# A change to a kernel

A Trainium2 kernel in raw Bass. Each change is traced through the code before it is run; then its result is given, and at the end why.

## The inputs

The reference program's inputs, by name, type and shape:

~~~text
L0_attn_hidden_states: float32 [1, 1024, 512]
L0_attn_up_w: float32 [128, 512]
L0_attn_gate_w: float32 [128, 512]
L0_attn_local_point: float32 [128]
L0_attn_local_approx_output: float32 [512, 128]
L0_attn_fuse_weight: float32 [512, 128, 6]
L0_attn_discount_factor: float32 [6]
L0_attn_ffn_gate_w: float32 [1248, 512]
L0_attn_ffn_up_w: float32 [1248, 512]
L0_attn_ffn_down_w: float32 [512, 1248]
L0_ffn_router_w: float32 [8, 512]
L0_ffn_router_b: float32 [8]
L0_ffn_A: float32 [8, 16, 512]
L0_ffn_Bm: float32 [8, 512, 16]
L1_attn_Wq: float32 [512, 512]
L1_attn_bq: float32 [512]
L1_attn_Wk: float32 [512, 512]
L1_attn_bk: float32 [512]
L1_attn_Wv: float32 [512, 512]
L1_attn_bv: float32 [512]
L1_attn_Wo: float32 [512, 512]
L1_attn_bo: float32 [512]
L1_ffn_base_W: float32 [512, 512]
L1_ffn_base_b: float32 [512]
L1_ffn_router_W: float32 [15, 512]
L1_ffn_router_b: float32 [15]
L1_ffn_A: float32 [8, 16, 512]
L1_ffn_B: float32 [8, 512, 16]
L1_ffn_expert_map: int32 [15]
~~~

## The kernel

This version passes the check below. Parts that the changes do not touch are left out, as marked.

~~~python
from contextlib import ExitStack
import numpy as np
import concourse.bass as bass
from concourse import mybir
F32 = mybir.dt.float32
F32R = mybir.dt.float32r
BF16 = mybir.dt.bfloat16
I32 = mybir.dt.int32
ALU = mybir.AluOpType
ACT = mybir.ActivationFunctionType
AX = mybir.AxisListType
P = 128
TOK, D = 1024, 512
KD = D // P
NT = TOK // P
HALF = TOK // 2
# ... lines 17 to 23 left out
NE = 8
# ... lines 25 to 27 left out
ROUTES = 2 * NE - 1
ROUTES_PAD = 16
HEADS, HD = 32, 16
# ... lines 31 to 37 stand in the diff
RESIDENT = ["lora_a", "lora_b"]
for _c in range(7):
# ... lines 40 to 42 left out
def weight_items():
    items, arrays = [], []
    def add(dest, name):
        if name not in arrays:
            arrays.append(name)
        items.append((dest, name))
    for half in range(2):
        add("ring", "gate_up")
        for c in range(FC):
# ... lines 52 to 65 stand in the diff
ITEMS, ARRAYS = weight_items()
def lay_out_weights(w):
# ... lines 68 to 74 left out
    at = {name: n for n, name in enumerate(ARRAYS)}
# ... lines 76 to 118 left out
NPROB = 8
VEC_POINT, VEC_ROUTER0, VEC_ROUTER1, VEC_Q, VEC_K = 0, 1, 2, 3, 3 + KD
VECS = VEC_K + KD
def psum_users():
    users = [("x", 0), ("x", 1)]
    for half in range(2):
        users += [("s", half), ("f", half * FC), ("l", half)]
        for c in range(1, FC):
# ... lines 127 to 134 stand in the diff
    for g in range(GROUPS):
        for s in range(STEPS):
            for hh in range(GH):
                for kind, k, part in extras(g, s, hh):
# ... lines 139 to 144 left out
                    if part == parts - 1 and parts > 1:
                        held = None
    return users
X_AFTER = (3, 4)
# ... lines 149 to 164 stand in the diff
        work = sum(u // GH + 1 for u in range(UNITS))
        n, done = 0, 0
        passed = 0
        for place in places:
            passed += step_width(place[1])
            while n < UNITS and done * total < passed * work:
                plan.setdefault(place, []).append(("max", g * UNITS + n, 0))
                done += n // GH + 1
                n += 1
# ... lines 174 to 189 stand in the diff
    return todo
def finished(g, s):
    return [(kind, k) for hh in range(GH) for kind, k, part in extras(g, s, hh) if part == PARTS.get(kind, 1) - 1]
USERS = psum_users()
USER_AT = {u: n for n, (u, _) in enumerate(USERS)}
def build(nc, stream, router1, x_in, vec, bias_rows, discount, expert_map, heads_dram, max_dram, u_dram, out):
    nodes = ExitStack()
    with nodes:
        def sem(name):
            return nodes.enter_context(nc.semaphore(name))
        def sb(stack, name, shape, dt=F32):
            return stack.enter_context(nc.sbuf_tensor(name, shape, dt))
        ident = sb(nodes, "ident", [P, P])
        causal = sb(nodes, "causal", [P, NT * P], BF16)
        x_sb = sb(nodes, "x_sb", [P, NT, D])
        xt_hi = sb(nodes, "xt_hi", [P, KD, TOK], F32R)
        xt_lo = sb(nodes, "xt_lo", [P, KD, TOK], F32R)
        stage = sb(nodes, "stage", [P, 2, SLOT])
        ring_hi = sb(nodes, "ring_hi", [P, 2, SLOT], F32R)
        ring_lo = sb(nodes, "ring_lo", [P, 2, SLOT], F32R)
# ... lines 210 to 216 left out
        logit = sb(nodes, "logit", [P, NT, ROUTES_PAD])
        prob = sb(nodes, "prob", [P, NT, ROUTES_PAD])
# ... lines 219 to 232 left out
        with block0:
# ... lines 234 to 245 left out
            term_f = sb(block0, "term_f", [P, 2, HALF])
            lora_h = sb(block0, "lora_h", [P, HALF])
            gate_x = sb(block0, "gate_x", [P, HT, NE, RANK])
            lgt = sb(block0, "lgt", [P, HALF])
# ... lines 250 to 257 stand in the diff
        probs = sb(block1, "probs", [P, NPROB, HALF])
        u_sb = sb(block1, "u_sb", [P, 2, HALF])
        u_all = sb(block1, "u_all", [P, TOK])
        den_all = sb(block1, "den_all", [P, TOK])
        maxcol = sb(block1, "maxcol", [P, 2, GH, NT])
# ... lines 263 to 266 left out
        lgt1 = probs[0:ROUTES_PAD, 0:2, :].rearrange("p a n -> p (a n)")
# ... lines 268 to 272 left out
        bank = [nodes.enter_context(nc.psum_tensor(f"bank{n}", [P, 512], F32)) for n in range(4)]
        S = {name: sem(name) for name in (
# ... lines 275 to 279 left out
            "lgt_ready l_a_ready lora_h_ready logit_ready exp_ready gate_ready l_b_ready hw_f_ready hw_hi_ready l_free "
            "out_ready out_free bias_landed rw_ready hw1_ready "
            "q_ready q_hi q_free k_ready k_hi k_free r_ready r_free a_ready a_free lt_ready w_ready w_free "
            "v_done v_free y_done y_free "
# ... lines 284 to 291 stand in the diff
            n = USER_AT[user]
            before = [u for u, at in USERS[:n] if at == USERS[n][1]]
            if not before:
                return None
            kind, k = before[-1]
# ... lines 297 to 301 left out
        def wait_slot(pe, user):
            f = freed(user)
            if f is not None:
                pe.wait_ge(*f)
        item_at, ring_at = {}, {}
        for n, (dest, name) in enumerate(ITEMS):
            item_at[(name, sum(1 for d, m in ITEMS[:n] if m == name))] = n
            if dest == "ring":
                ring_at[n] = len(ring_at)
        def ring_of(name, half=0):
# ... lines 312 to 318 stand in the diff
            if name == "gate_up":
# ... lines 320 to 327 stand in the diff
            if dest == "ring":
                r = ring_at[n] % 2
                return ring_hi[:, r, :], ring_lo[:, r, :]
            if dest == "resident":
                c = int(name[3:])
                return tuple(t[:, 2 * c:2 * c + 2, :].rearrange("p a n -> p (a n)") for t in (res_hi, res_lo))
            i = int(dest[-1])
# ... lines 335 to 346 stand in the diff
        block = nodes.enter_context(nc.Block())
        @block.sync
        def _(sp):
            def weights(n):
                if n >= 2:
                    sp.wait_ge(S["w_lo"], n - 1)
                sp.dma_start(stage[:, n % 2, :], stream[ARRAYS.index(ITEMS[n][1])]).then_inc(S[f"w_landed{n % 2}"], 16)
            sp.dma_start(x_sb[:, 0, :], x_in[0]).then_inc(S["x_landed0"], 16)
            sp.dma_start(x_sb[:, 1, :], x_in[1]).then_inc(S["x_landed1"], 16)
            weights(0)
# ... lines 357 to 386 stand in the diff
                sp.dma_start(bass.AP(first.tensor, first.offset, [[P, GH * NT], [GH * TOK, 2], [1, P]]),
# ... lines 388 to 397 stand in the diff
                sp.wait_ge(S["u_free"], e + 1)
                if e == 0:
                    sp.wait_ge(S["y_biased"], NT)
                if g % 2 == 0 and g > 0:
                    sp.wait_ge(S["attn_lo_ready"], 2 * (g // 2 - 1) + half + 1)
                sp.dma_start(u_dram[e], u_sb[:, e % 2, :]).then_inc(S[f"u_stored{half}"], 16)
                sp.wait_ge(S[f"u_stored{half}"], 16 * (g + 1))
                to = (slice(GH * HD * (g % 2), GH * HD * (g % 2 + 1)), slice(half * HALF, (half + 1) * HALF))
                for dst, row, step in ((u_all, 0, HALF), (den_all, HD, 0)):
# ... lines 407 to 424 stand in the diff
                    for name in LOAD_AT.get((g, s), []):
# ... lines 426 to 435 stand in the diff
                sp.wait_ge(S["out_sb_ready"], t + 1)
                sp.dma_start(out[t], x_sb[:, t, :]).then_inc(S["stored"], 16)
            sp.wait_ge(S["stored"], 16 * NT)
        @block.gpsimd
        def _(pool):
            pool.memset(ident[:], 0.0).then_inc(S["ident_ready"], 1)
# ... lines 442 to 445 left out
            pool.memset(prob[:], -1.0).then_inc(S["const_ready"], 1)
# ... lines 447 to 452 left out
            pool.affine_select(out=causal[:, (NT - 1) * P:], in_=causal[:, (NT - 1) * P:], compare_op=ALU.is_ge,
                               fill=MASKED, base=0, pattern=[[-1, P]], channel_multiplier=1
                               ).then_inc(S["const_ready"], 1)
            pool.iota(expert_id[:], pattern=[[1, NE]], base=0, channel_multiplier=0,
                      allow_small_or_imprecise_dtypes=True).then_inc(S["const_ready"], 1)
# ... lines 458 to 473 stand in the diff
                        b = GH * (STEPS * g + s)
                        pool.wait_ge(S["exp_done"], b + GH)
                        part = probs[:, b % NPROB:b % NPROB + GH, 0:P]
                        pool.affine_select(out=part, in_=part, compare_op=ALU.is_ge, fill=0.0, base=0,
# ... lines 478 to 480 left out
        def _(act):
            def split_hi(n):
                dest, name = ITEMS[n]
# ... lines 484 to 493 stand in the diff
                t = HT * (quad % 2)
# ... lines 495 to 515 left out
            act.activation(ratio[:], disc[:], ACT.Exp).then_inc(S["ratio_ready"], 1)
# ... lines 517 to 523 left out
            for half in range(2):
                term(half, 0)
                for c in range(FC):
# ... lines 527 to 542 left out
                    act.activation(silu[0:m, :], slot_of(("f", k))[0:m, 0, :], ACT.Silu).then_inc(S["silu_ready"], 1)
# ... lines 544 to 547 left out
                    if c == 0:
# ... lines 549 to 552 left out
                        act.wait_ge(S["logit_ready"], half + 1)
                        act.activation(prob[:, 0:HT, 0:NE], logit[:, 0:HT, 0:NE], ACT.Exp).then_inc(S["exp_ready"], 1)
# ... lines 555 to 558 left out
                    if c in X_AFTER:
                        turned_hi(2 + 2 * half + X_AFTER.index(c))
                    if c == FC - 1:
# ... lines 562 to 578 stand in the diff
                act.wait_ge(S["m_ready"], g + 1)
                if g >= 2:
                    act.wait_ge(S["negm_stored"], 16 * (g - 1))
                act.activation(negm[:, g % 2, 0, :], slot_of(("m", g))[0:GH * NT, 0, 0:P], ACT.Copy, scale=-1.0
                               ).then_inc(S["m_hi"], 1)
            def take_u(g, half):
                e = 2 * g + half
                act.wait_ge(S["pv_done"], STEPS * g + HT + NT * half)
                if g >= 1:
                    act.wait_ge(S[f"u_stored{half}"], 16 * g)
                act.activation(u_sb[:, e % 2, :], bank[3][:], ACT.Copy).then_inc(S["u_free"], 1)
# ... lines 590 to 614 stand in the diff
                        take_u(g, 0)
                    if s == LAG and g > 0:
                        take_u(g - 1, 1)
                    n = HALF - max(0, P * j - HALF * half)
                    for hh in range(GH):
# ... lines 620 to 622 left out
                            act.wait_ge(S["pv_done"], (b - NPROB) // GH + 1)
# ... lines 624 to 631 stand in the diff
                        attn_split_hi(*DIVIDE_AT[g, s])
                    for name in SPLIT_AT.get((g, s), []):
                        split_hi(item_at[(name, 0)])
# ... lines 635 to 638 left out
        def _(pe):
            def product(out_ap, a, b, start, stop):
                pe.matmul(out_ap, a[0], b[0], start=start, stop=False)
                pe.matmul(out_ap, a[0], b[1], start=False, stop=False)
                return pe.matmul(out_ap, a[1], b[0], start=False, stop=stop)
            xt = (xt_hi, xt_lo)
# ... lines 645 to 653 left out
            def from_xt(dst, w, m0, m1, tok0, n, last_sem=None):
                for k in range(KD):
                    last = product(dst, (w[0][:, k, m0:m1], w[1][:, k, m0:m1]),
                                   (xt_hi[:, k, tok0:tok0 + n], xt_lo[:, k, tok0:tok0 + n]), k == 0, k == KD - 1)
                return last
            def weight(name, half=0):
                n, hi, lo = ring_of(name, half)
                pe.wait_ge(S["w_lo"], n + 1)
                return tuple(t.rearrange("p (k m) -> p k m", k=KD) for t in (hi, lo))
# ... lines 663 to 665 left out
            for half in range(2):
# ... lines 667 to 672 left out
                from_xt(ps[:, 1, :], w, P, 2 * P, tok0, HALF).then_inc(S["s_ready"], 1)
# ... lines 674 to 680 left out
                def down(c):
                    k = half * FC + c
                    pe.wait_ge(S["f_free"], k + 1)
                    pe.wait_ge(S["w_lo"], res_item(f"down{c}") + 1)
                    if c == 0 and half == 1:
                        pe.wait_ge(S["out_free"], HT)
# ... lines 687 to 691 left out
                for c in range(FC):
# ... lines 693 to 698 left out
                    from_xt(ps[0:mu, 1, :], w, P, P + mu, tok0, HALF).then_inc(S["f_ready"], 1)
                    if c == 0:
                        wait_slot(pe, ("l", half))
                        pe.wait_ge(S["w_lo"], res_item("lora_a") + 1)
# ... lines 703 to 727 left out
                        out_products((hw_hi, hw_lo), "lora_b", None)
# ... lines 729 to 754 stand in the diff
            b1 = (hi1[:, D:], lo1[:, D:])
# ... lines 756 to 779 stand in the diff
                wait_slot(pe, ("m", g))
# ... lines 781 to 825 stand in the diff
                    pe.wait_ge(S["v_free"], NT)
# ... lines 827 to 834 stand in the diff
                half, j = QSTEPS[s]
                c0 = max(0, P * j - HALF * half)
# ... lines 837 to 850 left out
            for g in range(GROUPS):
                for s in range(STEPS):
                    for hh in range(GH):
                        score(g, s, hh)
                        for kind, u, part in extras(g, s, hh):
                            if kind == "max":
# ... lines 857 to 864 stand in the diff
                                    pe.wait_ge(S["w_lo"], len(ITEMS))
                                    wait_slot(pe, ("o", u))
                                out_project(2 * u + part // (KD - 1), part % (KD - 1))
# ... lines 868 to 872 left out
            pe.wait_ge(S["exp_done"], GH * STEPS * GROUPS)
            pe.wait_ge(S["u_free"], 2 * GROUPS)
# ... lines 875 to 877 left out
            for t in range(NT):
                pe.wait_ge(S["attn_lo_ready"], 2 * (KD - 1) + t // HT + 1)
                out_project(t, KD - 1).then_inc(S["o_ready"], 1)
        @block.vector
        def _(dve):
# ... lines 883 to 887 left out
            def split_lo(n):
                dve.wait_ge(S["w_hi"], n + 1)
                hi, lo = destination(n)
                dve.tensor_tensor(lo, stage[:, n % 2, :], hi.bitcast(F32), ALU.subtract).then_inc(S["w_lo"], 1)
            def statistics(quad):
                t0 = HT * (quad % 2)
                for t in range(t0, t0 + HT):
                    if quad >= 2:
                        dve.wait_ge(S["out_free"], (quad - 1) * HT)
# ... lines 897 to 907 left out
            def normalize(q):
                dst = xn if q < 6 else xn1
# ... lines 910 to 915 left out
            def turned_lo(q):
                t = 2 * (q % 4) * P
                dve.wait_ge(S["xt_hi_ready"], q + 1)
                for n in range(2):
                    at = (slice(None), slice(None), slice(t + n * P, t + (n + 1) * P))
# ... lines 921 to 925 left out
            def route(n_tok, routes, e):
# ... lines 927 to 930 left out
                dve.tensor_tensor(logit[:, 0:n_tok, 0:routes], src,
                                  wide(rowmax[:, 0:n_tok], (1, n_tok), (0, routes)), ALU.subtract
                                  ).then_inc(S["logit_ready"], 1)
                dve.wait_ge(S["exp_ready"], e + 1)
# ... lines 935 to 988 left out
            def take_out(half):
                for t in range(HT):
                    dve.tensor_tensor(x_sb[:, half * HT + t, :], bank[t][:, :], x_sb[:, half * HT + t, :], ALU.add
                                      ).then_inc(S["out_free"], 1)
            for half in range(2):
# ... lines 994 to 1007 left out
                for c in range(FC):
# ... lines 1009 to 1051 left out
                            normalize(q + 1)
                    if c == FC - 1:
# ... lines 1054 to 1060 stand in the diff
            invert_std(3)
            normalize(6)
# ... lines 1063 to 1068 left out
                              ).then_inc(S["rw_ready"], 1)
            dve.wait_ge(S["const_ready"], 5)
# ... lines 1071 to 1091 stand in the diff
                prod = hw_f1[:, t * NE * ROUTES:(t + 1) * NE * ROUTES].rearrange(
                    "p (e n) -> p e n", e=NE)
                last = dve.tensor_tensor(prod, wide(chosen[:, t, 0:ROUTES], (0, NE), (1, ROUTES)), onehot[:], ALU.mult)
            then(last)
# ... lines 1096 to 1103 stand in the diff
                              ).then_inc(S["w_free"], 1)
            dve.wait_ge(S["hw_hi_ready"], 3)
# ... lines 1106 to 1112 stand in the diff
                dve.wait_ge(S["max_ready"], u + 1)
                if g >= 2 and u % UNITS == 0:
# ... lines 1115 to 1121 stand in the diff
                                         negm[:, g % 2, 0, :].bitcast(F32), ALU.mult, ALU.subtract
                                         ).then_inc(S["m_free"], 1)
            def divide(m, half):
                k = 2 * m + half
                at = slice(half * HALF, (half + 1) * HALF)
                dve.wait_ge(S[f"u_landed{half}"], 32 * (2 * m + 2))
                then(dve.reciprocal(den_all[:, at], den_all[:, at]))
                dve.tensor_tensor(u_all[:, at], u_all[:, at], den_all[:, at], ALU.mult).then_inc(S["attn_f"], 1)
            def attn_split_lo(m, half):
                k = 2 * m + half
                at = slice(half * HALF, (half + 1) * HALF)
                dve.wait_ge(S["attn_hi_ready"], k + 1)
# ... lines 1134 to 1156 stand in the diff
                        divide(*DIVIDE_AT[g, s])
                        attn_split_lo(*DIVIDE_AT[g, s])
                    for name in SPLIT_AT.get((g, s), []):
# ... lines 1160 to 1163 left out
            dve.wait_ge(S["y_biased"], NT)
            for t in range(NT):
                dve.wait_ge(S["o_ready"], t + 1)
                dve.tensor_tensor(x_sb[:, t, :], o_bank(t), x_sb[:, t, :], ALU.add).then_inc(S["out_sb_ready"], 1)
def kernel(**inputs):
# ... lines 1169 to 1184 left out
    nc = bacc.Bacc("TRN2", target_bir_lowering=False, num_devices=1)
# ... lines 1186 to 1192 stand in the diff
    result = run_bass_kernel_spmd(nc, [{f"in_{n}": a for n, a in arrays.items()}], core_ids=[0])
    return result.results[0]["out_y"].reshape(1, TOK, D)
~~~

## The check

Each version is built for the chip and then run in the instruction-level simulator with its race detector on. The run must end, and the outputs must be finite and agree with the reference within bounds. A version can fail by a data race, a semaphore race, a deadlock, NaN or inf, wrong values, a read of memory that it has not written, or a refusal by the build. The simulator fills memory that was never written with NaN and refuses most reads of bytes that still belong to an earlier tile.

## Change 1, to the kernel above

~~~diff
--- before.py
+++ after.py
@@ -31,7 +31,9 @@
 GH = 4
 GROUPS = HEADS // GH
 QK_ROWS = 3 * HD
-ST_ROWS = QK_ROWS + 2
+SIDE = 64
+DOT_ROWS = SIDE + QK_ROWS
+ST_ROWS = DOT_ROWS + 2
 EPS = 1e-5
 MASKED = -1.0e30
 SLOT = 1024
@@ -52,14 +54,13 @@
             add("ring", f"ffn{c}")
             if half == 0:
                 add("resident", f"res{c}")
-    add("ring", "qk0")
+    for m in range(KD):
+        add("ring", f"qk{m}")
     add("ring", "lora1")
     for n in range(2):
         add(f"v{n}", f"wv{n}")
     for n in range(2):
         add(f"base{n}", f"base{n}")
-    for m in range(1, KD):
-        add("ring", f"qk{m}")
     for n in range(2):
         add(f"wo{n}", f"wo{n}")
     return items, arrays
@@ -127,8 +128,10 @@
             users.append(("f", half * FC + c))
             if c in X_AFTER:
                 users.append(("x", 2 + 2 * half + X_AFTER.index(c)))
-    users += [("x", 6), ("x", 7), ("q", 0), ("k", 0), ("r", 0), ("a", 0), ("q", 1), ("k", 1), ("w", 0)]
-    users += [("max", u) for u in range(UNITS)] + [("m", 0)]
+    users += [("x", 6), ("x", 7), ("r", 0)] + [(which, m) for m in range(KD) for which in ("q", "k")]
+    users += [("a", 0), ("w", 0)]
+    for g in range(2):
+        users += [("max", g * UNITS + u) for u in range(UNITS)] + [("m", g)]
     users = [(user, n % 2) for n, user in enumerate(users)]
     held = None
     last = users[-1][1]
@@ -149,16 +152,16 @@
 QSTEPS = [(0, j) for j in range(HT)] + [(1, j) for j in range(NT)]
 STEPS = len(QSTEPS)
 UNITS = GH * NT
-MAX_LEAD = 3
-MAX_END = 8
-PARTS = {"q": 8, "k": 8, "o": 6}
+MAX_START = 3
+MAX_END = 2
+PARTS = {"o": 6}
 def step_width(s):
     half, j = QSTEPS[s]
     return HALF - max(0, P * j - HALF * half)
 def max_plan():
     plan = {}
-    for g in range(1, GROUPS):
-        first = STEPS * (g - 1) - (MAX_LEAD if g > 1 else 0)
+    for g in range(2, GROUPS):
+        first = STEPS * (g - 2) + MAX_START
         places = [(p // STEPS, p % STEPS, hh) for p in range(first, STEPS * (g - 1) + MAX_END + 1)
                   for hh in range(GH)]
         total = sum(step_width(s) for _, s, _ in places)
@@ -174,16 +177,15 @@
         assert n == UNITS
     return plan
 MAX_PLAN = max_plan()
-PROJECT_AT = {("q", 2): (1, 2), ("k", 2): (1, 5), ("q", 3): (3, 2), ("k", 3): (3, 5)}
 OUT_AT = {("o", 0): (GROUPS - 1, 2), ("o", 1): (GROUPS - 1, 5)}
-LOAD_AT = {(1, 0): ["qk3"], (3, 8): ["wo0", "wo1"]}
-SPLIT_AT = {(0, 8): ["qk2"], (1, 8): ["qk3"], (4, 1): ["wo0"], (4, 3): ["wo1"]}
+LOAD_AT = {(0, 6): ["wo0", "wo1"]}
+SPLIT_AT = {(1, 1): ["wo0"], (1, 3): ["wo1"]}
 DIVIDE_AT = {(g, s): (g // 2 - 1, n) for g in range(2, GROUPS, 2) for n, s in ((0, 2), (1, 5))}
 def extras(g, s, hh):
     todo = list(MAX_PLAN.get((g, s, hh), []))
-    if g + 1 < GROUPS and (s, hh) == (MAX_END + 1, GH - 1):
+    if 1 <= g and g + 1 < GROUPS and (s, hh) == (MAX_END + 1, GH - 1):
         todo.append(("m", g + 1, 0))
-    for (kind, k), (g0, s0) in {**PROJECT_AT, **OUT_AT}.items():
+    for (kind, k), (g0, s0) in OUT_AT.items():
         part = GH * (s - s0) + hh
         if g == g0 and 0 <= part < PARTS[kind]:
             todo.append((kind, k, part))
@@ -250,8 +252,8 @@
             xn = sb(block0, "xn", [P, 2, D])
         block1 = ExitStack()
         nodes.enter_context(block1)
-        qst = sb(block1, "qst", [P, 3, 2, TOK], F32R)
-        kst = sb(block1, "kst", [P, 3, 2, TOK], F32R)
+        qst = sb(block1, "qst", [P, 2, GH, TOK], F32R)
+        kst = sb(block1, "kst", [P, 2, 2, TOK], F32R)
         attn_hi = sb(block1, "attn_hi", [P, KD, TOK], F32R)
         attn_lo = sb(block1, "attn_lo", [P, KD, TOK], F32R)
         v_sb = sb(block1, "v_sb", [P, NT, HEADS, HD + 1])
@@ -284,8 +286,16 @@
             "max_ready max_free m_ready m_hi m_free "
             "q_stored k_stored stacks0 stacks1 stacks2 negm_stored negm_landed u_stored0 u_stored1 "
             "st_ready exp_done masked pv_done u_free u_landed0 u_landed1 "
-            "attn_f attn_hi_ready attn_lo_ready y_biased o_ready out_sb_ready stored dve k_ones kst2 "
+            "attn_f attn_hi_ready attn_lo_ready y_biased o_ready out_sb_ready stored dve k_ones blank "
         ).split()}
+        def queries(g, side):
+            if g % 3 == 2:
+                return (ring_hi, ring_lo)[side][:]
+            return qst[:, g % 3, 2 * side:2 * side + 2, :]
+        def keys(g):
+            if g % 3 == 2:
+                return xt_hi[:, KD - 2:, :]
+            return kst[:, g % 3]
         def slot_of(user):
             return slot[USERS[USER_AT[user]][1]]
         def freed(user):
@@ -312,7 +322,7 @@
             n = item_at[(name, half)]
             r = ring_at[n] % 2
             return n, ring_hi[:, r, :], ring_lo[:, r, :]
-        hw1 = ring_of("qk1")[1:]
+        hw1 = ring_of(f"qk{KD - 1}")[1:]
         def ring_done(r):
             name = [m for d, m in ITEMS if d == "ring"][r]
             half = int(r > FC)
@@ -320,8 +330,6 @@
                 return S["s_ready"], half + 1
             if name.startswith("ffn"):
                 return S["f_ready"], half * FC + int(name[3:]) + 1
-            if name in ("lora1", "qk1"):
-                return S["y_done"], NT
             return S["k_ready"], int(name[2:]) + 1
         def destination(n):
             dest, name = ITEMS[n]
@@ -335,12 +343,12 @@
             if dest[0] == "v":
                 return attn_hi[:, i, :], attn_lo[:, i, :]
             if dest[0] == "b":
-                return qst[:, 2, i, :], kst[:, 2, i, :]
+                return attn_hi[:, 2 + i, :], attn_lo[:, 2 + i, :]
             return tuple(t[:, i, :] for t in (xt_hi, xt_lo))
         def res(name):
             return res_hi[:, RES_AT[name], :], res_lo[:, RES_AT[name], :]
         v_w = [t[:, 0:2, :].rearrange("p a (b n) -> p (a b) n", n=D) for t in (attn_hi, attn_lo)]
-        base_w = [t[:, 2, :, :].rearrange("p a (b n) -> p (a b) n", n=D) for t in (qst, kst)]
+        base_w = [t[:, 2:4, :].rearrange("p a (b n) -> p (a b) n", n=D) for t in (attn_hi, attn_lo)]
         wo_w = [t[:, 0:2, :].rearrange("p a (b n) -> p (a b) n", n=D) for t in (xt_hi, xt_lo)]
         nat = {("q", 0): attn_hi[:, 2, :], ("q", 1): attn_lo[:, 2, :],
                ("k", 0): attn_hi[:, 3, :], ("k", 1): attn_lo[:, 3, :]}
@@ -357,30 +365,31 @@
             sp.dma_start(x_sb[:, 2:4, :], x_in[2:4].rearrange("t p d -> p t d")).then_inc(S["x_landed2"], 16)
             weights(1)
             sp.dma_start(x_sb[:, 4:8, :], x_in[4:8].rearrange("t p d -> p t d")).then_inc(S["x_landed3"], 16)
-            for n in range(2, item_at[("qk1", 0)] + 1):
+            for n in range(2, item_at[("qk3", 0)] + 1):
                 weights(n)
             def stack(g):
                 m, z = g // 2, g % 3
                 if g >= 3:
                     sp.wait_ge(S["st_ready"], GH * STEPS * (g - 2))
-                if g == 2:
-                    sp.wait_ge(S["kst2"], 1)
-                sp.wait_ge(S["k_ones"], 1)
-                for n, (st, which) in enumerate(((qst, "q"), (kst, "k"))):
-                    sp.wait_ge(S[f"{which}_stored"], 48 * (m + 1))
+                if g < 3:
+                    sp.wait_ge(S["blank"], 3 * (g + 1))
+                for n, which in enumerate("qk"):
+                    sp.wait_ge(S[f"{which}_stored"], 32 * (m + 1))
                     for side in range(2):
                         first = heads_dram[m, n, GH * (g % 2) + side]
-                        sp.dma_start(st[64 * side:64 * side + QK_ROWS, z].bitcast(F32),
-                                     bass.AP(first.tensor, first.offset,
-                                             [[TOK, QK_ROWS], [2 * QK_ROWS * TOK, 2], [1, TOK]])
-                                     ).then_inc(S[f"stacks{z}"], 16)
+                        st = queries(g, side) if which == "q" else keys(g)
+                        for row, rows in ((0, 2 * HD), (2 * HD, HD)) if which == "q" else ((0, HD), (HD, 2 * HD)):
+                            at = SIDE * side + row
+                            sp.dma_start(st[at:at + rows].bitcast(F32),
+                                         bass.AP(first.tensor, first.offset,
+                                                 [[TOK, rows], [2 * 2 * HD * TOK, 2], [1, TOK]])
+                                         ).then_inc(S[f"stacks{z}"], 16)
             def store(which, m):
                 sp.wait_ge(S[f"{which}_free"], m + 1)
-                n = 0 if which == "q" else 1
-                for part, half in enumerate((0, 1, 0) if which == "q" else (0, 0, 1)):
-                    first = heads_dram[m, n, 0, part * HD]
-                    sp.dma_start(bass.AP(first.tensor, first.offset, [[QK_ROWS * TOK, 2 * GH], [TOK, HD], [1, TOK]]),
-                                 nat[which, half].bitcast(F32)).then_inc(S[f"{which}_stored"], 16)
+                for part in range(2):
+                    first = heads_dram[m, "qk".index(which), 0, part * HD]
+                    sp.dma_start(bass.AP(first.tensor, first.offset, [[2 * HD * TOK, 2 * GH], [TOK, HD], [1, TOK]]),
+                                 nat[which, part].bitcast(F32)).then_inc(S[f"{which}_stored"], 16)
             def neg_max(g):
                 sp.wait_ge(S["m_free"], g + 1)
                 first = max_dram[g, 0]
@@ -388,10 +397,9 @@
                              negm[:, g % 2].bitcast(F32)).then_inc(S["negm_stored"], 16)
                 sp.wait_ge(S["negm_stored"], 16 * (g + 1))
                 for side in range(2):
-                    first = max_dram[g, 0, side]
-                    at = 64 * side + QK_ROWS
-                    sp.dma_start(qst[at:at + 2, g % 3].bitcast(F32),
-                                 bass.AP(first.tensor, first.offset, [[GH * TOK, 2], [2 * TOK, 2], [1, TOK]])
+                    first = max_dram[g, 0, 2 * side]
+                    sp.dma_start(queries(g, side)[DOT_ROWS:ST_ROWS].bitcast(F32),
+                                 bass.AP(first.tensor, first.offset, [[GH * TOK, 2], [1, 2 * TOK]])
                                  ).then_inc(S["negm_landed"], 16)
             def gather(g, half):
                 e = 2 * g + half
@@ -407,18 +415,18 @@
                     first = u_dram[e, row]
                     sp.dma_start(dst[to], bass.AP(first.tensor, first.offset, [[32 * HALF, GH], [step, HD], [1, HALF]])
                                  ).then_inc(S[f"u_landed{half}"], 16)
-            store("q", 0)
-            store("k", 0)
-            stack(0)
-            stack(1)
-            store("q", 1)
-            store("k", 1)
-            weights(item_at[("qk2", 0)])
-            stack(2)
+            for m, name in enumerate(("lora1", "wv0", "wv1", "base0")):
+                store("q", m)
+                store("k", m)
+                weights(item_at[(name, 0)])
+                if m in (1, 2):
+                    stack(m - 1)
+            weights(item_at[("base1", 0)])
             neg_max(0)
+            neg_max(1)
             for g in range(GROUPS):
                 for s in range(STEPS):
-                    if s == 0 and 1 <= g and g + 2 < GROUPS:
+                    if s == 0 and g + 2 < GROUPS:
                         stack(g + 2)
                     if s == LAG + 1 and g > 0:
                         gather(g - 1, 1)
@@ -426,10 +434,7 @@
                         weights(item_at[(name, 0)])
                     if s == HT + LAG + 1:
                         gather(g, 0)
-                    for kind, k in finished(g, s - 1) if s > 0 else []:
-                        if kind in ("q", "k"):
-                            store(kind, k)
-                    if s == MAX_END + 2 and g + 1 < GROUPS:
+                    if s == MAX_END + 2 and 1 <= g and g + 1 < GROUPS:
                         neg_max(g + 1)
             gather(GROUPS - 1, 1)
             for t in range(NT):
@@ -458,16 +463,22 @@
             pool.wait_ge(S["out_free"], 8)
             for n, row in enumerate((bv_bc, base_bc, bo_bc)):
                 pool.dma_start(row, bias_rows[n].partition_broadcast(P)).then_inc(S["bias_landed"], 16)
-            pool.memset(kst[:, 0:2].rearrange("p a b n -> p (a b n)").bitcast(F32), 1.0).then_inc(S["k_ones"], 1)
+            def blank(g):
+                for side in range(2):
+                    pool.memset(queries(g, side).rearrange("p b n -> p (b n)").bitcast(F32), 0.0
+                                ).then_inc(S["blank"], 1)
+                pool.memset(keys(g).rearrange("p b n -> p (b n)").bitcast(F32), 1.0).then_inc(S["blank"], 1)
+            blank(0)
             pool.memset(v_sb[:], 1.0).then_inc(S["k_ones"], 1)
+            blank(1)
             pool.wait_ge(S["bias_landed"], 48)
             pool.tensor_tensor(bo_bc, bo_bc, base_bc, ALU.add).then_inc(S["k_ones"], 1)
-            pool.wait_ge(S["k_ones"], 3)
+            pool.wait_ge(S["k_ones"], 2)
             for t in range(NT):
                 pool.wait_ge(S["y_free"], t + 1)
                 pool.tensor_tensor(x_sb[:, t, :], x_sb[:, t, :], bo_bc, ALU.add).then_inc(S["y_biased"], 1)
             pool.wait_ge(S["y_done"], NT)
-            pool.memset(kst[:, 2].rearrange("p b n -> p (b n)").bitcast(F32), 1.0).then_inc(S["kst2"], 1)
+            blank(2)
             for g in range(GROUPS):
                 for s, (half, j) in enumerate(QSTEPS):
                     if j >= HT * half:
@@ -484,10 +495,13 @@
                 act.wait_ge(S[f"w_landed{n % 2}"], 16 * (n // 2 + 1))
                 if dest == "ring" and ring_at[n] >= 2:
                     act.wait_ge(*ring_done(ring_at[n] - 2))
-                if dest in ("v0", "base0"):
+                if dest == "v0":
                     act.wait_ge(S["out_free"], 8)
+                if dest == "base0":
+                    act.wait_ge(S["q_stored"], 32 * KD)
+                    act.wait_ge(S["k_stored"], 32 * KD)
                 if dest == "wo0":
-                    act.wait_ge(S["k_ready"], KD)
+                    act.wait_ge(S["y_done"], NT)
                 act.activation(destination(n)[0], stage[:, n % 2, :], ACT.Copy).then_inc(S["w_hi"], 1)
             def std(quad):
                 act.wait_ge(S["stat_ready"], quad + 1)
@@ -562,17 +576,15 @@
                         if half == 0:
                             split_hi(item_at[("ffn0", 1)])
                         else:
-                            split_hi(item_at[("lora1", 0)])
+                            split_hi(item_at[("qk1", 0)])
             std(3)
             turned_hi(6)
             turned_hi(7)
-            for name in ("wv0", "wv1", "base0", "base1"):
-                split_hi(item_at[(name, 0)])
             def project_hi(which, m):
                 bias = vec_sb[:, VEC_Q + m:VEC_Q + m + 1] if which == "q" else vec_sb[:, VEC_K + m:VEC_K + m + 1]
                 act.wait_ge(S[f"{which}_ready"], m + 1)
                 if m >= 1:
-                    act.wait_ge(S[f"{which}_stored"], 48 * m)
+                    act.wait_ge(S[f"{which}_stored"], 32 * m)
                 act.activation(nat[which, 0], slot_of((which, m))[:].rearrange("p a n -> p (a n)"), ACT.Identity,
                                bias=bias).then_inc(S[f"{which}_hi"], 1)
             def neg_max_hi(g):
@@ -590,25 +602,30 @@
             def attn_split_hi(m, half):
                 k = 2 * m + half
                 act.wait_ge(S["attn_f"], k + 1)
-                if m == 2:
-                    act.wait_ge(S["q_stored"], 48 * KD)
-                    act.wait_ge(S["k_stored"], 48 * KD)
+                if k == 0:
+                    act.wait_ge(S["y_done"], NT)
                 at = slice(half * HALF, (half + 1) * HALF)
                 act.activation(attn_hi[:, m, at], u_all[:, at], ACT.Copy).then_inc(S["attn_hi_ready"], 1)
             project_hi("q", 0)
+            act.wait_ge(S["logit_ready"], 3)
+            act.activation(prob[:, :, 0:ROUTES], logit[:, :, 0:ROUTES], ACT.Exp).then_inc(S["exp_ready"], 1)
             project_hi("k", 0)
-            split_hi(item_at[("qk1", 0)])
+            for m, name in enumerate(("qk2", "qk3", "lora1"), 1):
+                split_hi(item_at[(name, 0)])
+                project_hi("q", m)
+                project_hi("k", m)
+            split_hi(item_at[("wv0", 0)])
+            split_hi(item_at[("wv1", 0)])
             act.wait_ge(S["a_ready"], 1)
             act.activation(lora_h1, slot_of(("a", 0))[:].rearrange("p a n -> p (a n)"), ACT.Copy
                            ).then_inc(S["a_free"], 1)
-            act.wait_ge(S["logit_ready"], 3)
-            act.activation(prob[:, :, 0:ROUTES], logit[:, :, 0:ROUTES], ACT.Exp).then_inc(S["exp_ready"], 1)
-            project_hi("q", 1)
-            project_hi("k", 1)
             act.wait_ge(S["w_free"], 1)
-            act.wait_ge(S["k_ready"], 2)
+            act.wait_ge(S["k_ready"], KD)
             act.activation(hw1[0], hw_f1, ACT.Copy).then_inc(S["hw_hi_ready"], 1)
-            neg_max_hi(0)
+            for n in range(2):
+                split_hi(item_at[(f"base{n}", 0)])
+            for g in range(2):
+                neg_max_hi(g)
             for g in range(GROUPS):
                 for s, (half, j) in enumerate(QSTEPS):
                     if s == HT + LAG:
@@ -624,8 +641,6 @@
                         act.activation(probs[:, b % NPROB, 0:n], bank[b % 3][:, 0:n], ACT.Exp, scale=HD ** -0.5
                                        ).then_inc(S["exp_done"], 1)
                     for kind, k in finished(g, s):
-                        if kind in ("q", "k"):
-                            project_hi(kind, k)
                         if kind == "m":
                             neg_max_hi(k)
                     if (g, s) in DIVIDE_AT:
@@ -729,26 +744,31 @@
                 down(FC - 1)
             turn(6)
             turn(7)
-            def project(which, m, part):
+            def project(which, m):
                 w = weight(f"qk{m}")
-                at = slice(0, P) if which == "q" else slice(P, 2 * P)
-                if part == 0:
-                    wait_slot(pe, (which, m))
-                n, k = part // KD, part % KD
-                last = product(slot_of((which, m))[:, n, :], tuple(x[:, k, at] for x in w),
-                               tuple(x[:, k, n * HALF:(n + 1) * HALF] for x in xt), k == 0, k == KD - 1)
-                if part == 2 * KD - 1:
-                    last.then_inc(S[f"{which}_ready"], 1)
+                at = 0 if which == "q" else P
+                wait_slot(pe, (which, m))
+                for n in range(2):
+                    last = from_xt(slot_of((which, m))[:, n, :], w, at, at + P, n * HALF, HALF)
+                last.then_inc(S[f"{which}_ready"], 1)
             pe.wait_ge(S["x_free"], 8)
-            for which in ("q", "k"):
-                for part in range(2 * KD):
-                    project(which, 0, part)
             wait_slot(pe, ("r", 0))
             pe.wait_ge(S["rw_ready"], 1)
             for n in range(2):
                 last = from_xt(slot_of(("r", 0))[0:ROUTES_PAD, n, :], (rw_hi, rw_lo), 0, ROUTES_PAD, n * HALF, HALF)
             last.then_inc(S["r_ready"], 1)
-            w1 = weight("lora1")
+            project("q", 0)
+            pe.wait_ge(S["r_free"], 1)
+            pe.wait_ge(S["out_free"], 8)
+            for t in range(NT):
+                last = pe.transpose(bank[0][:, t * ROUTES_PAD:(t + 1) * ROUTES_PAD], lgt1[:, t * P:(t + 1) * P],
+                                    ident[0:ROUTES_PAD, 0:ROUTES_PAD])
+            last.then_inc(S["lt_ready"], 1)
+            project("k", 0)
+            for m in range(1, KD):
+                project("q", m)
+                project("k", m)
+            pe.wait_ge(S["w_lo"], item_at[("lora1", 0)] + 1)
             wait_slot(pe, ("a", 0))
             n1, hi1, lo1 = ring_of("lora1")
             a1 = tuple(t[:, 0:D].rearrange("p (k m) -> p k m", k=KD) for t in (hi1, lo1))
@@ -756,24 +776,17 @@
             for n in range(2):
                 last = from_xt(slot_of(("a", 0))[:, n, :], a1, 0, P, n * HALF, HALF)
             last.then_inc(S["a_ready"], 1)
-            pe.wait_ge(S["r_free"], 1)
-            pe.wait_ge(S["out_free"], 8)
-            for t in range(NT):
-                last = pe.transpose(bank[0][:, t * ROUTES_PAD:(t + 1) * ROUTES_PAD], lgt1[:, t * P:(t + 1) * P],
-                                    ident[0:ROUTES_PAD, 0:ROUTES_PAD])
-            last.then_inc(S["lt_ready"], 1)
             def maxima(u):
                 g, i, hh = u // UNITS, u % UNITS // GH, u % GH
                 wait_slot(pe, ("max", u))
                 if u % UNITS == 0:
-                    pe.wait_ge(S[f"stacks{g % 3}"], 64 * (g // 3 + 1))
-                at = 64 * (hh % 2)
+                    pe.wait_ge(S[f"stacks{g % 3}"], 128 * (g // 3 + 1))
                 n = (i + 1) * P
                 for b in range(-(-n // 512)):
                     c = min(n, 512 * (b + 1))
                     last = pe.matmul(slot_of(("max", u))[:, b, 0:c - 512 * b],
-                                     qst[at:at + QK_ROWS, g % 3, hh // 2, i * P:(i + 1) * P],
-                                     kst[at:at + QK_ROWS, g % 3, hh // 2, 512 * b:c], start=True, stop=True)
+                                     queries(g, hh % 2)[0:DOT_ROWS, hh // 2, i * P:(i + 1) * P],
+                                     keys(g)[0:DOT_ROWS, hh // 2, 512 * b:c], start=True, stop=True)
                 last.then_inc(S["max_ready"], 1)
             def turn_maxima(g):
                 pe.wait_ge(S["max_free"], UNITS * (g + 1))
@@ -781,45 +794,47 @@
                 pe.transpose(slot_of(("m", g))[0:GH * NT, 0, 0:P],
                              maxcol[:, g % 2].rearrange("p h i -> p (h i)"), ident[:]).then_inc(S["m_ready"], 1)
             def values(t):
-                if t >= 2:
-                    pe.wait_ge(S["v_free"], t - 1)
+                if t >= 4:
+                    pe.wait_ge(S["v_free"], t - 3)
                 for k in range(KD):
-                    last = product(bank[2 * (t % 2)][:, :], tuple(x[:, k, t * P:(t + 1) * P] for x in xt),
+                    last = product(bank[t % 4][:, :], tuple(x[:, k, t * P:(t + 1) * P] for x in xt),
                                    tuple(x[:, k, :] for x in v_w), k == 0, k == KD - 1)
-                last.then_inc(S["v_done"], 1)
+                    if k == KD - 1:
+                        last.then_inc(S["v_done"], 1)
+                    maxima(GH * t + k)
             def linear(t):
-                if t >= 2:
-                    pe.wait_ge(S["y_free"], t - 1)
-                dst = bank[2 * (t % 2) + 1][:, :]
+                if t == 0:
+                    pe.wait_ge(S["v_free"], NT)
+                if t >= 4:
+                    pe.wait_ge(S["y_free"], t - 3)
                 for k in range(KD):
-                    product(dst, tuple(x[:, k, t * P:(t + 1) * P] for x in xt), tuple(x[:, k, :] for x in base_w),
-                            k == 0, False)
-                product(dst, tuple(x[:, t * P:(t + 1) * P] for x in hw1), b1, False, True
+                    product(bank[t % 4][:, :], tuple(x[:, k, t * P:(t + 1) * P] for x in xt),
+                            tuple(x[:, k, :] for x in base_w), k == 0, False)
+                    if k < KD - 1:
+                        maxima(UNITS + GH * t + k)
+                product(bank[t % 4][:, :], tuple(x[:, t * P:(t + 1) * P] for x in hw1), b1, False, True
                         ).then_inc(S["y_done"], 1)
-            for which in ("q", "k"):
-                for part in range(2 * KD):
-                    project(which, 1, part)
+                maxima(UNITS + GH * t + KD - 1)
             pe.wait_ge(S["gate_ready"], 3)
             wait_slot(pe, ("w", 0))
             for t in range(NT):
                 last = pe.transpose(slot_of(("w", 0))[:, t // 4, t % 4 * P:(t % 4 + 1) * P],
                                     gate_x1[:, t].rearrange("p e r -> p (e r)"), ident[:])
             last.then_inc(S["w_ready"], 1)
-            pe.wait_ge(S["w_lo"], item_at[("base1", 0)] + 1)
+            pe.wait_ge(S["w_lo"], item_at[("wv1", 0)] + 1)
             for t in range(NT):
                 values(t)
-                if t == 0:
-                    pe.wait_ge(S["hw1_ready"], 1)
+            turn_maxima(0)
+            pe.wait_ge(S["w_lo"], item_at[("base1", 0)] + 1)
+            pe.wait_ge(S["hw1_ready"], 1)
+            for t in range(NT):
                 linear(t)
-                for u in range(GH * t, GH * (t + 1)):
-                    maxima(u)
-            turn_maxima(0)
+            turn_maxima(1)
             def score(g, s, hh):
                 half, j = QSTEPS[s]
                 b = GH * (STEPS * g + s) + hh
                 q0 = max(P * j, HALF * half)
                 n = HALF * (half + 1) - q0
-                at = 64 * (hh % 2)
                 if b >= 3:
                     pe.wait_ge(S["exp_done"], b - 2)
                 else:
@@ -827,8 +842,8 @@
                     pe.wait_ge(S["y_free"], NT)
                 if s == 0 and hh == 0:
                     pe.wait_ge(S["negm_landed"], 32 * (g + 1))
-                pe.matmul(bank[b % 3][:, 0:n], kst[at:at + ST_ROWS, g % 3, hh // 2, j * P:(j + 1) * P],
-                          qst[at:at + ST_ROWS, g % 3, hh // 2, q0:q0 + n], start=True, stop=True
+                pe.matmul(bank[b % 3][:, 0:n], keys(g)[0:ST_ROWS, hh // 2, j * P:(j + 1) * P],
+                          queries(g, hh % 2)[0:ST_ROWS, hh // 2, q0:q0 + n], start=True, stop=True
                           ).then_inc(S["st_ready"], 1)
             def weigh_values(k):
                 g, s = k // STEPS, k % STEPS
@@ -857,8 +872,6 @@
                                 maxima(u)
                             elif kind == "m":
                                 turn_maxima(u)
-                            elif kind in ("q", "k"):
-                                project(kind, u, part)
                             elif kind == "o":
                                 if part == 0:
                                     pe.wait_ge(S["attn_lo_ready"], 2 * (KD - 1))
@@ -1054,7 +1067,7 @@
                         if half == 0:
                             split_lo(item_at[("ffn0", 1)])
                         else:
-                            split_lo(item_at[("lora1", 0)])
+                            split_lo(item_at[("qk1", 0)])
             dve.wait_ge(S["h_used"], 2 * FC)
             take_out(1)
             statistics(3)
@@ -1071,21 +1084,17 @@
             then(dve.tensor_copy(map_f[:], map_i[:]))
             then(dve.tensor_tensor(onehot[:], wide(map_f[:], (0, NE), (1, ROUTES)),
                                    wide(expert_id[:], (1, NE), (0, ROUTES)), ALU.is_equal))
-            for name in ("wv0", "wv1", "base0", "base1"):
-                split_lo(item_at[(name, 0)])
             def project_lo(which, m):
                 col = (VEC_Q if which == "q" else VEC_K) + m
                 dve.wait_ge(S[f"{which}_hi"], m + 1)
                 dve.scalar_tensor_tensor(nat[which, 1], slot_of((which, m))[:].rearrange("p a n -> p (a n)"),
                                          vec_sb[:, col:col + 1], nat[which, 0].bitcast(F32), ALU.add, ALU.subtract
                                          ).then_inc(S[f"{which}_free"], 1)
-            project_lo("q", 0)
-            project_lo("k", 0)
-            split_lo(item_at[("qk1", 0)])
             dve.wait_ge(S["r_ready"], 1)
             dve.tensor_scalar(lgt1, slot_of(("r", 0))[0:ROUTES_PAD].rearrange("p a n -> p (a n)"),
                               vec_sb[0:ROUTES_PAD, VEC_ROUTER1:VEC_ROUTER1 + 1], None, ALU.add
                               ).then_inc(S["r_free"], 1)
+            project_lo("q", 0)
             dve.wait_ge(S["lt_ready"], 1)
             route(NT, ROUTES, 2)
             for t in range(NT):
@@ -1096,8 +1105,13 @@
             then(dve.tensor_reduce(gate[:].rearrange("p t e -> p (t e)"),
                                    hw_f1[:, 0:NT * NE * ROUTES].rearrange("p (e n) -> p e n", n=ROUTES), AX.X, ALU.add))
             spread(gate_x1, gate, NT)
-            project_lo("q", 1)
-            project_lo("k", 1)
+            project_lo("k", 0)
+            for m, name in enumerate(("qk2", "qk3", "lora1"), 1):
+                split_lo(item_at[(name, 0)])
+                project_lo("q", m)
+                project_lo("k", m)
+            split_lo(item_at[("wv0", 0)])
+            split_lo(item_at[("wv1", 0)])
             dve.wait_ge(S["w_ready"], 1)
             dve.wait_ge(S["a_free"], 1)
             dve.tensor_tensor(hw_f1, slot_of(("w", 0))[:].rearrange("p a n -> p (a n)"), lora_h1, ALU.mult
@@ -1106,7 +1120,7 @@
             dve.tensor_tensor(hw1[1], hw_f1, hw1[0].bitcast(F32), ALU.subtract
                               ).then_inc(S["hw1_ready"], 1)
             dve.wait_ge(S["bias_landed"], 48)
-            dve.wait_ge(S["k_ones"], 2)
+            dve.wait_ge(S["k_ones"], 1)
             def row_max(u):
                 g, i, hh = u // UNITS, u % UNITS // GH, u % GH
                 n = (i + 1) * P
@@ -1115,7 +1129,7 @@
                     dve.wait_ge(S["m_ready"], g - 1)
                 score = slot_of(("max", u))[:].rearrange("p a n -> p (a n)")[:, 0:n]
                 dve.tensor_tensor_reduce(score, score, causal[:, NT * P - n:], 1.0, -3.0e38, ALU.add, ALU.max,
-                                         maxcol[:, g % 2, hh, i:i + 1]).then_inc(S["max_free"], 1)
+                                         maxcol[:, g % 2, 2 * (hh % 2) + hh // 2, i:i + 1]).then_inc(S["max_free"], 1)
             def neg_max_lo(g):
                 dve.wait_ge(S["m_hi"], g + 1)
                 dve.scalar_tensor_tensor(negm[:, g % 2, 1, :], slot_of(("m", g))[0:GH * NT, 0, 0:P], -1.0,
@@ -1134,23 +1148,28 @@
                 dve.tensor_tensor(attn_lo[:, m, at], u_all[:, at], attn_hi[:, m, at].bitcast(F32), ALU.subtract
                                   ).then_inc(S["attn_lo_ready"], 1)
             for t in range(NT):
+                for hh in range(GH - 1):
+                    row_max(GH * t + hh)
                 dve.wait_ge(S["v_done"], t + 1)
-                dve.tensor_tensor(v_sb[:, t, :, 0:HD], bank[2 * (t % 2)][:].rearrange("p (h d) -> p h d", d=HD),
+                dve.tensor_tensor(v_sb[:, t, :, 0:HD], bank[t % 4][:].rearrange("p (h d) -> p h d", d=HD),
                                   bv_bc.rearrange("p (h d) -> p h d", d=HD), ALU.add
                                   ).then_inc(S["v_free"], 1)
+                row_max(GH * t + GH - 1)
+                if t in (1, 3):
+                    split_lo(item_at[(f"base{t // 2}", 0)])
+            neg_max_lo(0)
+            for t in range(NT):
+                for hh in range(GH - 1):
+                    row_max(UNITS + GH * t + hh)
                 dve.wait_ge(S["y_done"], t + 1)
-                dve.tensor_tensor(x_sb[:, t, :], bank[2 * (t % 2) + 1][:, :], x_sb[:, t, :], ALU.add
-                                  ).then_inc(S["y_free"], 1)
-                for u in range(GH * t, GH * (t + 1)):
-                    row_max(u)
-            neg_max_lo(0)
+                dve.tensor_tensor(x_sb[:, t, :], bank[t % 4][:, :], x_sb[:, t, :], ALU.add).then_inc(S["y_free"], 1)
+                row_max(UNITS + GH * t + GH - 1)
+            neg_max_lo(1)
             for g in range(GROUPS):
                 for s in range(STEPS):
                     for kind, k in finished(g, s):
                         if kind == "max":
                             row_max(k)
-                        elif kind in ("q", "k"):
-                            project_lo(kind, k)
                         elif kind == "m":
                             neg_max_lo(k)
                     if (g, s) in DIVIDE_AT:
@@ -1186,7 +1205,7 @@
     args = [nc.dram_tensor(f"in_{n}", a.shape, mybir.dt.from_np(a.dtype), kind="ExternalInput").ap()
             for n, a in arrays.items()]
     y = nc.dram_tensor("out_y", (NT, P, D), F32, kind="ExternalOutput").ap()
-    heads_dram = nc.dram_tensor("heads_dram", (KD, 2, 2 * GH, QK_ROWS, TOK), F32).ap()
+    heads_dram = nc.dram_tensor("heads_dram", (KD, 2, 2 * GH, 2 * HD, TOK), F32).ap()
     max_dram = nc.dram_tensor("max_dram", (GROUPS, 2, GH, TOK), F32).ap()
     u_dram = nc.dram_tensor("u_dram", (2 * GROUPS, P, HALF), F32).ap()
     build(nc, *args, heads_dram, max_dram, u_dram, y)
~~~

### Trace

1. Hunks in order.
- ST_ROWS goes from 50 to 114, DOT_ROWS = 112, SIDE = 64.
- The item order becomes qk0..qk3, lora1, wv, base, wo.
- `psum_users` puts r first, then q0,k0..q3,k3, a, w, then the maxima and "m" of groups 0 and 1.
- MAX_PLAN covers g >= 2; the q/k parts leave the group loop; LOAD_AT and SPLIT_AT move wo earlier.
- qst is [P,2,4,TOK] and kst is [P,2,2,TOK]; `queries`/`keys` place g%3 == 2 in ring_hi/ring_lo and xt_hi[2:4].
- hw1 moves to the qk3 ring slot; base weights move to attn[2:4].
- SP: stacks use 8 DMAs, stores use 2, and `neg_max(0); neg_max(1)` run back to back.
- Pool: `blank(0..2)`. ACT, PE and DVE are reordered, with maxima of groups 0 and 1 inside `values` and `linear`. maxcol columns are permuted and heads_dram is 2*HD rows.

2. Space. qst was 3*2*4096 = 24576 bytes and is now 2*4*4096 = 32768. kst was 24576 and is now 16384. The sum stays 49152, so attn_hi keeps its address.

3. Stack contents. Stores put hi in rows 0..15 and lo in rows 16..31. q copies (0, 32 rows) then (32, 16 rows from row 0), giving hi,lo,hi. k copies (0,16) then (16,32), giving hi,hi,lo. The products match the old (0,1,0) and (0,0,1). Queries of side 0 hold zeros in rows 48..111, and side 1 in rows 0..63, so the other side's keys and the ones in rows 48..63 add 0. Rows 112,113 of keys are 1.0. The operands start at partition 0 and span 112 or 114 rows. The increments are 2*2*2 DMAs * 16 = 128, which is the PE wait.

4. Negated maxima. maxcol index is 2*(hh%2)+hh//2, so hh 0,1,2,3 go to 0,2,1,3. `max_dram[g, 0, 2 * side]` with `[[GH * TOK, 2], [1, 2 * TOK]]` reads indices 2*side and 2*side+1, heads hh//2 = 0,1 of that side. The element counts match: 2*2*1024. A shape difference alone is already used by the store of `nat` to an 8x16x1024 pattern.

5. Ring. Each half has FC+1 ring items, so qk0 has an even number: qk0 and qk2 and lora1 in slot 0, qk1 and qk3 in slot 1. lora1 waits `k_ready` 3 (qk2 read). hw1 is written after `k_ready` KD. `blank(2)` waits `y_done` NT, after the last reads of hw1, b1 and xt_hi. wo uses xt[0:2] and also waits `y_done`.

6. Did removing the early wv splits lose a wait on block0 memory? `project_hi("q", 0)` writes attn_hi[:,2] without the `out_free` wait that wv0 carried. It waits `q_ready`; PE reached q0 after `rw_ready`, which DVE issued after `take_out(1)`. That closes it for the printed accesses. The block0 buffers at lines 234-245 are not printed.

7. Item pipeline. ACT and DVE both split qk1, qk2, qk3, lora1, wv0, wv1, base0, base1, wo0, wo1. SP's `weights(lora1)` needs w_lo through qk2, which DVE splits after `project_lo("k", 0)`. `weights(wv0)` needs qk3, split after project k1; `weights(base0)` needs wv0. No cycle. base0 overwrites nat only after `q_stored` and `k_stored` reach 128.

8. Could the `q_stored` wait of `stack(0)` (32) be met by store 1? SP issued store q1 before it. But store q1 waits `q_free` 2, and `project_hi("q", 1)` waits `act.wait_ge(S[f"{which}_stored"], 32 * m)` = 32. Store q1 therefore starts only after both DMAs of store q0 landed. Closed.

9. Values and maxima. t=0: products k=0..3 into bank 0 and maxima 0..3 in the slots; DVE does row_max 0,1,2, v_done 1, row_max 3. PE signals v_done before maxima 3, so no cycle. t=4 waits `v_free` 1 for bank 0; t=7 waits 4. `linear(0)` waits `v_free` 8. `turn_maxima(0)` waits max_free 32; ACT's `neg_max_hi(0)` is behind base1's split, whose load waits only for wv1's w_lo. It proceeds.

10. Is `negm_landed` still sound? `neg_max(g)` issues two DMAs, each `.then_inc(S["negm_landed"], 16)`, and nothing on SP waits for them. The next call waits `m_free` 2 and then `negm_stored` 32, neither of which counts the landings of group 0. PE's waiter is `pe.wait_ge(S["negm_landed"], 32 * (g + 1))`: 32 at g=0.
In the old code, `m_free` 2 came from `turn_maxima(1)` inside group 0, after score(0,0,0) had waited for 32, so group 1's increments could not exist at that wait. Now PE runs `linear(t)` for all t, then `turn_maxima(1)`, and only then score(0,0,0). The wait for 32 is reached with four DMAs possibly issued, worth 64.

11. Does the queue order save it? All four are SP DMAs. The Trainium skill's DMA page says completion is not FIFO per issuing engine, and that two DMAs in flight on one semaphore let the later one's early engine increments fill the earlier one's count. A 2-partition destination makes k small, so most of each 16 is even written by the sequencer at once. The wait on `negm_stored` counts the DRAM store of group 1, a different DMA, and none of `negm_landed`'s increments. The question stays open in the failing sense.

12. Other groups. `neg_max(2)` needs `m_free` 3, from `turn_maxima(2)` at (1,3), after score(1,0,0) waited 64; so only the first pair is exposed. The stacks semaphores are per z: stack(3) waits `st_ready` 48, after group 0's use of stacks0. `blank` is counted by Pool alone in order. `k_ones` 1 is the v_sb memset, before the bo_bc add that makes 2.

13. Maxima plan. For g=2 the places run from step 3 of group 0 to step 2 of group 1; stack(2) is issued at group 0, s=0, behind `blank` 9, which Pool reaches after `y_done`, before its masks. No deadlock appears.

14. Weighing. The arithmetic, slots and pipeline close. The one fault is the shared `negm_landed`: the wait for 32 can be met by group 1's increments in place of group 0's. It follows from the ordering edges on every schedule, whether or not the data arrives late. The forecast is a semaphore race.

Verdict before the run: it fails with a semaphore race (chance of passing: 17 in 100).

### Result

The version failed with a semaphore race.

~~~text
SemaphoreRace: SP (I-190) increments semaphore 173:negm_landed from 32 to 48 and is not ordered after PE (I-4029)'s wait for it >= 32, which can be met by SP (I-185) (incremented it to 16), SP (I-186) (incremented it to 32) and also by SP (I-186) (incremented it to 32) and this update: on hardware the wait may pass after either.
~~~

## Trying a fix

Step 10 found this fault: SP's I-185 and I-186 are group 0's increments, I-190 belongs to `neg_max(1)`, and I-4029 is PE's wait for 32. A repair must order group 1's landings after group 0's; a wait inside `neg_max` does so for every group.

~~~diff
--- before.py
+++ after.py
@@ -397,4 +397,6 @@
                              negm[:, g % 2].bitcast(F32)).then_inc(S["negm_stored"], 16)
                 sp.wait_ge(S["negm_stored"], 16 * (g + 1))
+                if g > 0:
+                    sp.wait_ge(S["negm_landed"], 32 * g)
                 for side in range(2):
                     first = max_dram[g, 0, 2 * side]
~~~

SP issues group 1's two landing DMAs only after `negm_landed` reaches 32, so their increments follow the ones PE counts. Group 0's DMAs need nothing further from PE, so the new wait cannot close a cycle, and for later groups PE has already waited for the same count. The remaining risk is a second fault behind this one, such as an unordered access to the moved buffers, whose block0 neighbours are partly left out. Chance of passing: 79 in 100.

The patched version passed the check.

The run confirms that the added wait clears the race and that no second fault shows in this check; it was not run on a chip. It cures the fault, with the change otherwise kept. The word "must" in the try is too strong: a semaphore for each group, or group 1's landings ordered after PE's wait, would also remove the race. From group 2 on the wait adds nothing, since `m_free` already follows PE's wait.

## Why change 1 failed

A wait for at least a count is safe from an uncounted increment that is ordered after the wait, or after the increments that it counts. In the passing kernel the first held: `turn_maxima(1)` came inside group 0, after the first score's wait. The Trainium skill's DMA page agrees that two DMAs in flight can fill each other's count. Whether a chip would read rows 112 and 113 before they land was not run.

The trace in hindsight. The forecast was right. Step 10 decided it, with step 11 supplying the rule; the four DMAs' total of 64 recounts correctly, as does step 1's ST_ROWS: 3*16+2 = 50 before and 64+48+2 = 114 after.
Step 14's claim that the race stands on every schedule fits the message, which speaks of order. The result settles step 11's open question for the checker. Step 6 rested on block0 buffers left out, and said so; steps 9 and 13, on cycles, are supported by the patched version passing.

To carry over. When a change moves a producer call ahead so that two rounds of DMAs can be in flight on one semaphore, check that the waiter's threshold for the first round is passed before the second round's DMAs can be issued; otherwise make the second round wait for the first to land, or give each round in flight its own semaphore.
